# A change to a kernel

A Trainium2 kernel in raw Bass. Each change is traced through the code before it is run; then its result is given, and at the end why.

## The inputs

From the reference program:

~~~python
kernel_name = 'mk_gnn_resnorm_d4_gnn_r64_5678f9'
~~~

The reference program's inputs, by name, type and shape:

~~~text
x: float32 [100000, 64]
src: int32 [50000]
dst: int32 [50000]
edge_weight: float32 [50000]
edge_weight_n2: float32 [50000]
L0_gnn_W1_l: float32 [64, 64]
L0_gnn_b1: float32 [64]
L0_gnn_W1_r: float32 [64, 64]
L0_gnn_W2_l: float32 [64, 64]
L0_gnn_b2: float32 [64]
L0_gnn_W2_r: float32 [64, 64]
L1_gnn_W: float32 [64, 64]
L1_gnn_b: float32 [64]
L1_gnn_deg_coeff: float32 [2]
L1_gnn_coeff_param: float32 [3]
L1_gnn_scale_param: float32 [1]
L2_gnn_Wq: float32 [64, 64]
L2_gnn_Wk: float32 [64, 64]
L2_gnn_Wv: float32 [64, 64]
L3_gnn_W: float32 [128, 64]
L3_gnn_b: float32 [64]
~~~

## The kernel

This version passes the check below. Parts that the changes do not touch are left out, as marked.

~~~python
from contextlib import ExitStack
import concourse.bass as bass
from concourse import mybir
ALU = mybir.AluOpType
ACT = mybir.ActivationFunctionType
AX_X = mybir.AxisListType.X
F32 = mybir.dt.float32
I32 = mybir.dt.int32
P = 128
LANES = 125
D = 64
HEADS = 4
DH = D // HEADS
ROW2 = D + HEADS
G = 20
K = 16
SUB = 8
SKIP = 1 << 20
DMA = 16
def at(offset_ap):
    return bass.IndirectOffsetOnAxis(ap=offset_ap, axis=0)
class Memory:
    pass
class Phase(ExitStack):
    def __init__(self, nc, name):
        super().__init__()
        self.nc, self.name, self.sems = nc, name, []
    def sem(self, x):
        self.sems.append(self.nc.alloc_semaphore(self.name + x))
        return self.sems[-1]
    def sb(self, x, shape, dt=F32):
        return self.enter_context(self.nc.sbuf_tensor(self.name + x, shape, dt))
    def bank(self, x):
        return self.enter_context(self.nc.psum_tensor(self.name + x, [P, 512], F32))
    def block(self):
        return self.enter_context(self.nc.Block())
    def __exit__(self, *error):
        ended = super().__exit__(*error)
        if error[0] is None:
            self.nc.clear_and_free_semaphores(self.sems)
            self.nc.all_engine_barrier()
        return ended
def need(engine, sem, value):
    if not isinstance(value, int) or value > 0:
        engine.wait_ge(sem, value)
def rounds(engine, count, stages):
    last = max(lag for _, lag in stages)
    first = 2 + last + last % 2
    def straight(t):
        for f, lag in stages:
            if 0 <= t - lag < count:
                f(t - lag, (t - lag) % 2, (t - lag) // 2)
    assert count % 2 == 0 and count > first
    for t in range(first):
        straight(t)
    with engine.Fori(first // 2, count // 2) as i:
        for k in range(2):
            for f, lag in stages:
                f(2 * i + (k - lag), (k - lag) % 2, i + (k - lag) // 2)
    for t in range(count, count + last):
        straight(t)
def columns(dram):
    return dram.rearrange("(p t) d -> p t d", p=LANES)
def set_up(nc, m, w):
    name = "setup_"
    with Phase(nc, name) as ctx:
        sem, sb, bank = ctx.sem, ctx.sb, ctx.bank
        loaded, cleared, zeroed, zero_tile = sem("loaded"), sem("cleared"), sem("zeroed"), sem("zero_tile")
# ... lines 69 to 89 left out
        def _(sp):
            for tile, src in small:
                sp.dma_start(tile[:, :], src).then_inc(loaded, DMA)
            sp.wait_ge(cleared, 1)
            for tile, src in twice:
                sp.dma_start(tile[0:D, 0:D], src).then_inc(loaded, DMA)
                sp.dma_start(tile[D:P, D:P], src).then_inc(loaded, DMA)
            sp.dma_start(m.wqkv[0:D, 0:D], w["wq"]).then_inc(loaded, DMA)
            sp.dma_start(m.wqkv[D:P, D:2 * D], w["wk"]).then_inc(loaded, DMA)
            sp.dma_start(m.wqkv[D:P, 2 * D:3 * D], w["wv"]).then_inc(loaded, DMA)
            sp.wait_ge(zero_tile, 1)
            sums_d = m.sum_d.rearrange("(p t) d -> p (t d)", p=LANES)
            sums_s = m.sum_s.rearrange("(p t) d -> p (t d)", p=LANES)
            for i in range(16):
                sp.dma_start(sums_d[:, i * zw:(i + 1) * zw], zero[:, 0:zw]).then_inc(zeroed, DMA)
            for i in range(16):
                sp.dma_start(sums_s[:, i * zw2:(i + 1) * zw2], zero[:, 0:zw2]).then_inc(zeroed, DMA)
            sp.wait_ge(zeroed, 32 * DMA)
            sp.wait_ge(loaded, DMA * (len(small) + 2 * len(twice) + 3))
        @block.gpsimd
        def _(pool):
            for tile, _ in twice:
                pool.memset(tile[:, :], 0.0)
            pool.memset(m.wqkv[:, :], 0.0).then_inc(cleared, 1)
            pool.memset(m.ones[:, :], 1.0)
            pool.memset(zero[:, :], 0.0).then_inc(zero_tile, 1)
        @block.scalar
        def _(act):
            act.wait_ge(vec_step, 2)
            act.activation(cexp[:, :], cexp[:, :], ACT.Exp).then_inc(act_done, 1)
            act.activation(sca[:, 0:1], scp[:, :], ACT.Abs).then_inc(act_done, 1)
            act.wait_ge(act_done, 2)
            act.activation(sca[:, 1:2], sca[:, 0:1], ACT.Exp, scale=-1.0).then_inc(act_done, 1)
            act.wait_ge(act_done, 3)
            act.activation(sca[:, 2:3], sca[:, 1:2], ACT.Ln, bias=1.0).then_inc(act_done, 1)
        @block.vector
        def _(vec):
            vec.wait_ge(loaded, DMA * (len(small) + 2 * len(twice) + 3))
            vec.tensor_reduce(cmax[:, :], coef[:, :], AX_X, ALU.max).then_inc(vec_step, 1)
            vec.wait_ge(vec_step, 1)
            vec.tensor_scalar(cexp[:, :], coef[:, :], cmax[:, 0:1], None, ALU.subtract).then_inc(vec_step, 1)
            vec.wait_ge(act_done, 1)
            vec.tensor_reduce(csum[:, :], cexp[:, :], AX_X, ALU.add).then_inc(vec_step, 1)
            vec.wait_ge(vec_step, 3)
            vec.reciprocal(csum[:, :], csum[:, :]).then_inc(vec_step, 1)
            vec.wait_ge(act_done, 4)
            vec.scalar_tensor_tensor(out=scp[:, :], in0=scp[:, :], scalar=0.0, in1=sca[:, 2:3],
                                     op0=ALU.max, op1=ALU.add).then_inc(vec_step, 1)
            vec.wait_ge(vec_step, 5)
            vec.tensor_scalar(m.mix[:, :], cexp[:, :], csum[:, 0:1], scp[:, 0:1], ALU.mult, ALU.mult)
def sort_edges(nc, m, name, key_in, other_in, weights, key_out, other_out, base_out):
    E = key_in.shape[0]
# ... lines 142 to 144 left out
    W = n // P
    LW = W.bit_length() - 1
    LN_ = n.bit_length() - 1
    blocks = W // P
    full, rest = E // W, E % W
    with Phase(nc, name) as ctx:
        sem, sb, bank = ctx.sem, ctx.sb, ctx.bank
        loaded, prepared, act_done, vec_step = sem("loaded"), sem("prepared"), sem("act_done"), sem("vec_step")
# ... lines 153 to 160 left out
        ps = [ctx.enter_context(nc.psum_tensor(f"{name}ps{i}", [P, W], F32)) for i in range(3)]
# ... lines 162 to 175 left out
        def halves(ap, stride):
            v = ap.rearrange("p (a two r) -> p a two r", two=2, r=stride)
            return v[:, :, 0, :], v[:, :, 1, :]
        def halves2(ap, stride):
            v = ap.rearrange("p l (a two r) -> p l a two r", two=2, r=stride)
            return v, None
# ... lines 182 to 184 left out
        def _(sp):
            sp.wait_ge(padded, 2 + len(floats))
            for tile, src in ints + floats:
                sp.dma_start(tile[0:full, :], src[0:full * W].rearrange("(p c) -> p c", p=full)).then_inc(loaded, DMA)
                if rest:
                    sp.dma_start(tile[full:full + 1, 0:rest], src[full * W:E].rearrange("(p c) -> p c", p=1)).then_inc(loaded, DMA)
            sp.wait_ge(prepared, 2)
            outs = [(ki, key_out), (oi, other_out)] + ([(wa, base_out)] if weights else [])
            for tile, dst in outs:
                sp.dma_start(dst[0:full * W].rearrange("(p c) -> p c", p=full), tile[0:full, :]).then_inc(stored, DMA)
                if rest:
                    sp.dma_start(dst[full * W:E].rearrange("(p c) -> p c", p=1), tile[full:full + 1, 0:rest]).then_inc(stored, DMA)
            sp.wait_ge(stored, DMA * len(outs) * (2 if rest else 1))
        @block.gpsimd
        def _(pool):
            pool.memset(ki[:, :], SKIP).then_inc(padded, 1)
            pool.memset(oi[:, :], 0).then_inc(padded, 1)
            for tile, _ in floats:
                pool.memset(tile[:, :], 0.0).then_inc(padded, 1)
        n_loads = (2 + len(floats)) * (2 if rest else 1)
        @block.scalar
        def _(act):
            if weights:
                act.wait_ge(vec_step, 1)
                act.activation(az[:, :], z[:, :], ACT.Abs).then_inc(act_done, 1)
                act.wait_ge(act_done, 1)
                act.activation(az[:, :], az[:, :], ACT.Exp, scale=-1.0).then_inc(act_done, 1)
                act.wait_ge(act_done, 2)
                act.activation(az[:, :], az[:, :], ACT.Ln, bias=1.0).then_inc(act_done, 1)
            act.wait_ge(prepared, 1)
            cur, swaps, turns = 0, 0, 0
            for s in steps:
                if s[0] == "swap":
                    if swaps:
                        act.wait_ge(swapped, 3 * swaps)
                    if turns:
                        act.wait_ge(copied, turns)
                    act.copy(load[1 - cur][:, :, :], load[cur][:, :, :]).then_inc(act_done, 1)
                    cur, swaps = 1 - cur, swaps + 1
                elif s[0] == "turn":
                    turns += 1
        @block.tensor
        def _(pe):
            cur, swaps, turns, flips = 0, 0, 0, 0
            pe.wait_ge(prepared, 1)
            for s in steps:
                if s[0] == "swap":
                    cur, swaps = 1 - cur, swaps + 1
                elif s[0] == "flip":
                    flips += 1
                else:
                    pe.wait_ge(swapped, 3 * swaps)
                    if turns % 2 == 0:
                        pe.wait_ge(flipped, flips)
                    if turns:
                        pe.wait_ge(copied, turns)
                    for b in range(blocks):
                        c = slice(b * P, (b + 1) * P)
                        pe.transpose(ps[0][:, c], key[cur][:, c], m.ident[:, :])
                        pe.transpose(ps[1][:, c], load[cur][:, 0, c], m.ident[:, :])
                        t = pe.transpose(ps[2][:, c], load[cur][:, 1, c], m.ident[:, :])
                    t.then_inc(turned, 1)
                    turns += 1
        @block.vector
        def _(vec):
            vec.wait_ge(loaded, DMA * n_loads)
            if weights:
                vec.tensor_scalar(z[:, :], wb[:, :], m.deg[:, 0:1], m.deg[:, 1:2], ALU.mult, ALU.add).then_inc(vec_step, 1)
                vec.wait_ge(act_done, 3)
                vec.wait_ge(vec_step, 1)
                vec.scalar_tensor_tensor(out=z[:, :], in0=z[:, :], scalar=0.0, in1=az[:, :],
                                         op0=ALU.max, op1=ALU.add).then_inc(vec_step, 1)
                vec.wait_ge(vec_step, 2)
                vec.tensor_tensor(z[:, :], z[:, :], wa[:, :], ALU.mult).then_inc(vec_step, 1)
# ... lines 259 to 268 left out
            for s in steps:
# ... lines 270 to 299 left out
                else:
# ... lines 301 to 311 left out
                    vec.wait_ge(act_done, base_act + swaps + 1)
                    vec.wait_ge(vec_step, (4 if weights else 0) + swaps + 1)
                    for l in range(2):
                        plo, phi = halves(load[cur][:, l, :], s[1])
# ... lines 316 to 323 left out
def edge_plan(nc, m, name, key_dram, columns_f, plan, fields, carry_mask, fix_idx, fix_inv):
    EC = m.ecols
    with Phase(nc, name) as ctx:
        sem, sb, bank = ctx.sem, ctx.sb, ctx.bank
        loaded, step, turned, next_set = sem("loaded"), sem("step"), sem("turned"), sem("next_set")
        ki = sb("ki", [LANES, EC], I32)
        nxt_i, nxt = sb("nxt_i", [LANES, 1], I32), sb("nxt", [LANES, 1])
        key, same, on = sb("key", [LANES, EC]), sb("same", [LANES, EC]), sb("on", [LANES, EC])
        ones, cnt, first = sb("ones", [LANES, EC]), sb("cnt", [LANES, EC]), sb("first", [LANES, EC])
        bc = sb("bc", [LANES, LANES])
        t1, t2, t3 = sb("t1", [LANES, 1]), sb("t2", [LANES, 1]), sb("t3", [LANES, 1])
# ... lines 335 to 342 left out
        def _(sp):
            sp.dma_start(ki[:, :], lanes(key_dram)).then_inc(loaded, DMA)
            for f, (src, _) in columns_f.items():
                sp.dma_start(others[f][:, :], lanes(src)).then_inc(loaded, DMA)
            sp.wait_ge(next_set, 1)
            sp.dma_start(nxt_i[0:LANES - 1, :], lanes(key_dram)[1:LANES, 0:1],
                         allow_slow_non_contiguous=True).then_inc(loaded, DMA)
        @block.vector
        def _(vec):
            count = 0
            def did(ins):
                nonlocal count
                ins.then_inc(step, 1)
                count += 1
                vec.wait_ge(step, count)
            vec.memset(nxt_i[:, :], -1).then_inc(next_set, 1)
            vec.memset(same[:, 0:1], 0.0)
            did(vec.memset(ones[:, :], 1.0))
            vec.wait_ge(loaded, DMA * (2 + len(columns_f)))
            vec.tensor_copy(nxt[:, :], nxt_i[:, :])
            did(vec.tensor_copy(key[:, :], ki[:, :]))
            vec.tensor_tensor(same[:, 1:EC], key[:, 1:EC], key[:, 0:EC - 1], ALU.is_equal)
            vec.tensor_tensor(on[:, 0:EC - 1], key[:, 1:EC], key[:, 0:EC - 1], ALU.is_equal)
            vec.tensor_tensor(on[:, EC - 1:EC], key[:, EC - 1:EC], nxt[:, :], ALU.is_equal)
            vec.tensor_scalar(first[:, :], key[:, :], key[:, 0:1], None, ALU.is_equal)
            vec.tensor_tensor(t1[:, :], key[:, 0:1], key[:, EC - 1:EC], ALU.is_equal)
            did(vec.tensor_scalar(bc[:, :], m.ones[0:LANES, 0:LANES], key[:, 0:1], None, ALU.mult))
            vec.scalar_tensor_tensor(out=field("to"), in0=by_chunk(on), scalar=float(SKIP), in1=by_chunk(key),
                                     op0=ALU.mult, op1=ALU.add)
            vec.tensor_copy(field("same"), by_chunk(same))
            for f, tile in others.items():
                vec.tensor_copy(field(f), by_chunk(tile))
            vec.tensor_tensor_scan(cnt[:, :], same[:, :], ones[:, :], 0.0, ALU.mult, ALU.add)
            did(vec.tensor_tensor(t1[:, :], t1[:, :], on[:, EC - 1:EC], ALU.mult))
            did(vec.scalar_tensor_tensor(out=t2[:, :], in0=t1[:, :], scalar=float(SKIP), in1=key[:, 0:1],
                                         op0=ALU.mult, op1=ALU.add))
            vec.tensor_copy(fix_idx[:, :], t2[:, :])
            vec.wait_ge(turned, 1)
            did(vec.scalar_tensor_tensor(out=carry_mask[:, :], in0=psb[0:LANES, 0:LANES], scalar=key[:, EC - 1:EC],
                                         in1=m.before[:, :], op0=ALU.is_equal, op1=ALU.mult))
            vec.wait_ge(turned, 2)
            did(vec.tensor_copy(t3[:, :], psc[0:LANES, 0:1]))
            did(vec.scalar_tensor_tensor(out=cnt[:, :], in0=first[:, :], scalar=t3[:, 0:1], in1=cnt[:, :],
                                         op0=ALU.mult, op1=ALU.add))
            vec.tensor_reduce(t1[:, :], first[:, :], AX_X, ALU.add)
            did(vec.reciprocal(cnt[:, :], cnt[:, :]))
            did(vec.tensor_tensor(t1[:, :], t1[:, :], t3[:, :], ALU.add))
            if fix_inv is not None:
                vec.tensor_copy(field("inv"), by_chunk(cnt))
                did(vec.reciprocal(fix_inv[:, :], t1[:, :]))
        @block.tensor
        def _(pe):
            pe.wait_ge(step, 3)
            pe.transpose(psb[0:LANES, 0:LANES], bc[:, :], m.ident[0:LANES, 0:LANES]).then_inc(turned, 1)
            pe.wait_ge(step, 6)
            pe.matmul(psc[0:LANES, 0:1], carry_mask[:, :], cnt[:, EC - 1:EC], start=True, stop=True).then_inc(turned, 1)
def edge_phase(nc, m, name, kind, tables, plan, fields, sums, carry_mask, fix_idx, fix_inv=None):
    NCH = m.ecols // G
    NI = NCH // 2
    NF = len(fields)
    NG = fields.index("to")
    NS = NF - NG - 1
    flag = lambda f: fields.index(f) - NG - 1
    W = tables[0].shape[1]
    mean, cosine, heads = kind == "mean", kind == "cosine", kind == "heads"
    width = D if mean else ROW2
    SW = ROW2 if heads else D
    GATHERED = DMA * G * NG
    SCATTERED = DMA * G
    QC = 4
    T = G // QC
    with Phase(nc, name) as ctx:
        sem, sb, bank = ctx.sem, ctx.sb, ctx.bank
# ... lines 416 to 424 left out
        fix = sb("fix", [LANES, width])
        chain = sb("chain", [LANES, 2, G, D]) if mean else out
        source = rows if mean else out
        ps_c = bank("ps_c")
        begun = sem("begun")
        if mean:
            scaled = sem("scaled")
        else:
            step, act_math = sem("step"), sem("act_math")
            turned, turned_copied, projected, proj_copied, proj_used = sem("turned"), sem("turned_copied"), sem("projected"), sem("proj_copied"), sem("proj_used")
            projection = m.wg if cosine else m.wqkv
            PW = projection.shape[1]
            prod = sb("prod", [LANES, G, D])
            turned_rows = sb("turned_rows", [P, 2, QC * LANES])
            proj = sb("proj", [LANES, 2, G, PW])
            ps_t = [bank("ps_t0"), bank("ps_t1")]
            ps_q = [bank(f"ps_q{i}") for i in range(4)]
        if cosine:
            sq_read, biased = sem("sq_read"), sem("biased")
            sq = sb("sq", [LANES, G, 2 * D])
            dot, nrm, sim, att = sb("dot", [LANES, G]), sb("nrm", [LANES, G, 2]), sb("sim", [LANES, 2, G]), sb("att", [LANES, G])
        if heads:
            att, wts = sb("att", [LANES, G * HEADS]), sb("wts", [LANES, G * HEADS])
        block = ctx.block()
        @block.gpsimd
        def _(pool):
            def gathers(c, h, u):
                need(pool, from_ready, c + 1)
                need(pool, rows_used, c - 1)
                pool.sem_inc(begun)
                for g in range(NG):
                    for j in range(G):
                        pool.indirect_dma_start(out=rows[:, h, j, g * W:(g + 1) * W], out_offset=None,
                                                in_=tables[g], in_offset=at(idx_from[:, h, g, j:j + 1])
                                                ).then_inc(gathered[h], DMA)
            def scatters(c, h, u):
                need(pool, flags_ready, c + 1)
                if mean:
                    need(pool, scaled, c + 1)
                else:
                    need(pool, scan, G * c + G + 1)
                pool.sem_inc(begun)
                for j in range(G):
                    pool.indirect_dma_start(out=sums, out_offset=at(idx_to[:, h, j:j + 1]), in_=out[:, h, j, :],
                                            in_offset=None, bounds_check=m.nodes - 1, oob_is_err=False
                                            ).then_inc(scattered[h], DMA)
            pool.memset(fix[:, :], 0.0).then_inc(fix_clear, 1)
            rounds(pool, NCH, [(gathers, 0), (scatters, 1)])
            for h in range(2):
                pool.wait_ge(scattered[h], SCATTERED * NI)
            pool.wait_ge(fix_clear, 1)
            pool.indirect_dma_start(out=fix[:, :], out_offset=None, in_=sums, in_offset=at(fix_idx[:, 0:1]),
                                    bounds_check=m.nodes - 1, oob_is_err=False).then_inc(fix_in, DMA)
            pool.wait_ge(fixed, 1)
            pool.indirect_dma_start(out=sums, out_offset=at(fix_idx[:, 0:1]), in_=fix[:, :], in_offset=None,
                                    bounds_check=m.nodes - 1, oob_is_err=False).then_inc(fix_out, DMA)
            pool.wait_ge(fix_out, DMA)
        @block.scalar
        def _(act):
            def stage_from(c, h, u):
                need(act, gathered[h], GATHERED * u)
                act.copy(idx_from[:, h, :, :], plan[:, c, 0:NG, :]).then_inc(from_ready, 1)
            def stage_flags(c, h, u):
                need(act, scattered[h], SCATTERED * u)
                act.copy(idx_to[:, h, :], plan[:, c, NG, :])
                act.copy(flags[:, h, :, :], plan[:, c, NG + 1:NF, :]).then_inc(flags_ready, 1)
            def copy_projections(c, h, q):
                for n in (2 * q, 2 * q + 1):
                    need(act, projected, 2 * T * c + n + 1)
                    if n == 0:
                        need(act, proj_used, c - 1)
                    act.copy(proj[:, h, 2 * n:2 * n + 2, :],
                             ps_q[(2 * T * h + n) % 4][0:LANES, :].rearrange("p (a b) -> p a b", a=2)[:, :, 0:PW]
                             ).then_inc(proj_copied, 1)
            def lengths(c, h, u):
                need(act, biased, c + 1)
                need(act, sq_read, c)
                act.activation(sq[:, :, :], proj[:, h, :, :], ACT.Square).then_inc(act_math, 1)
                need(act, sq_read, c + 1)
                act.activation(nrm[:, :, :], nrm[:, :, :], ACT.Sqrt).then_inc(act_math, 1)
            def projections(c, h, u):
                for q in range(T):
                    need(act, turned, T * c + q + 1)
                    need(act, projected, 2 * (T * c + q - 1))
                    act.copy(turned_rows[:, (T * h + q) % 2, :], ps_t[(T * h + q) % 2][:, 0:QC * LANES]).then_inc(turned_copied, 1)
                    if q:
                        copy_projections(c, h, q - 1)
                copy_projections(c, h, T - 1)
            def exponentials(c, h, u):
                need(act, step, 5 * c + 3)
                act.activation(wts[:, :], att[:, :], ACT.Exp).then_inc(act_math, 1)
            own = [(projections, 0), (lengths, 0)] if cosine else [(projections, 0), (exponentials, 0)] if heads else []
            rounds(act, NCH, [(stage_from, 0), (stage_flags, 0)] + own)
        @block.tensor
        def _(pe):
            def turn(c, h, q):
                need(pe, turned_copied, T * c + q - 1)
                for r in range(QC):
                    ins = pe.transpose(ps_t[(T * h + q) % 2][:, r * LANES:(r + 1) * LANES], rows[:, h, QC * q + r, :],
                                       m.ident[0:LANES, 0:LANES])
                ins.then_inc(turned, 1)
            def project(c, h, q):
                need(pe, turned_copied, T * c + q + 1)
                for n in (2 * q, 2 * q + 1):
                    need(pe, proj_copied, 2 * T * c + n - 3)
                    for r in range(2):
                        col = (n % 2) * 2 + r
                        ins = pe.matmul(ps_q[(2 * T * h + n) % 4][0:LANES, r * 256:r * 256 + PW],
                                        turned_rows[:, (T * h + q) % 2, col * LANES:(col + 1) * LANES],
                                        projection[:, :], start=True, stop=True)
                    ins.then_inc(projected, 1)
            def project_chunk(c, h, u):
                need(pe, gathered[h], GATHERED * (u + 1))
                turn(c, h, 0)
                for q in range(1, T):
                    turn(c, h, q)
                    project(c, h, q - 1)
                need(pe, turned, T * (c + 1))
                pe.nop().then_inc(rows_used, 1)
                project(c, h, T - 1)
            if not mean:
                rounds(pe, NCH, [(project_chunk, 0)])
            pe.wait_ge(scan, G * NCH + 1)
            pe.matmul(ps_c[0:LANES, 0:SW], carry_mask[:, :], chain[:, 1, G - 1, 0:SW], start=True, stop=True).then_inc(carried, 1)
        @block.vector
        def _(vec):
            STEPS = {"mean": 0, "cosine": 8, "heads": 5}[kind]
            def messages(c, h, u):
                n = 0
                def did(ins):
                    nonlocal n
                    n += 1
                    ins.then_inc(step, 1)
                    need(vec, step, STEPS * c + n)
                if cosine:
                    wr, wc = proj[:, h, :, 0:D], proj[:, h, :, D:2 * D]
                    vec.wait_ge(proj_copied, 2 * T * (c + 1))
                    both = proj[:, h, :, :].rearrange("p g (a d) -> p (g a) d", a=2)
                    vec.tensor_tensor(both, both, m.bg[:, :].unsqueeze(1).to_broadcast([LANES, 2 * G, D]), ALU.add
                                      ).then_inc(biased, 1)
                    vec.wait_ge(biased, c + 1)
                    did(vec.tensor_tensor(prod[:, :, :], wr, wc, ALU.mult))
                    vec.tensor_reduce(dot[:, :], prod[:, :, :], AX_X, ALU.add)
                    vec.wait_ge(act_math, 2 * c + 1)
                    vec.tensor_reduce(nrm[:, :, :], sq[:, :, :].rearrange("p g (a d) -> p g a d", a=2), AX_X, ALU.add).then_inc(sq_read, 1)
                    vec.wait_ge(act_math, 2 * c + 2)
                    did(vec.tensor_tensor(att[:, :], nrm[:, :, 0], nrm[:, :, 1], ALU.mult))
                    did(vec.tensor_scalar(att[:, :], att[:, :], 1e-8, None, ALU.max))
                    did(vec.reciprocal(att[:, :], att[:, :]))
                    did(vec.tensor_tensor(dot[:, :], dot[:, :], att[:, :], ALU.mult))
                    vec.tensor_scalar(sim[:, 0, :], dot[:, :], 0.0, m.mix[:, 0:1], ALU.max, ALU.mult)
                    did(vec.tensor_scalar(sim[:, 1, :], dot[:, :], 0.0, m.mix[:, 1:2], ALU.min, ALU.mult))
                    did(vec.tensor_tensor(att[:, :], sim[:, 0, :], sim[:, 1, :], ALU.add))
                    did(vec.tensor_tensor(att[:, :], att[:, :], flags[:, h, flag("base"), :], ALU.mult))
                    need(vec, scattered[h], SCATTERED * u)
                    vec.tensor_tensor(out[:, h, :, 0:D], wc, att[:, :].unsqueeze(2).to_broadcast([LANES, G, D]), ALU.mult
                                      ).then_inc(proj_used, 1)
                    vec.wait_ge(proj_used, c + 1)
                if heads:
                    vec.wait_ge(proj_copied, 2 * T * (c + 1))
                    did(vec.tensor_tensor(prod[:, :, :], proj[:, h, :, 0:D], proj[:, h, :, D:2 * D], ALU.mult))
                    did(vec.tensor_reduce(att[:, :], prod[:, :, :].rearrange("p g (a d) -> p (g a) d", a=HEADS), AX_X, ALU.add))
                    did(vec.tensor_scalar(att[:, :], att[:, :], 10.0, -10.0, ALU.min, ALU.max))
                    vec.wait_ge(act_math, c + 1)
                    need(vec, scattered[h], SCATTERED * u)
                    did(vec.tensor_copy(out[:, h, :, D:ROW2], wts[:, :].rearrange("p (g a) -> p g a", a=HEADS)))
                    did(vec.tensor_copy(prod[:, :, :].rearrange("p g (a d) -> p (g a) d", a=HEADS),
                                        wts[:, :].unsqueeze(2).to_broadcast([LANES, G * HEADS, DH])))
                    vec.tensor_tensor(out[:, h, :, 0:D], proj[:, h, :, 2 * D:3 * D], prod[:, :, :], ALU.mult).then_inc(proj_used, 1)
                    vec.wait_ge(proj_used, c + 1)
                assert n == STEPS, n
            def chunk(c, h, u):
# ... lines 597 to 599 left out
                for j in range(G):
                    prev = chain[:, 1 - h, G - 1, 0:SW] if j == 0 else chain[:, h, j - 1, 0:SW]
                    vec.wait_ge(scan, G * c + j + 1)
                    vec.scalar_tensor_tensor(out=chain[:, h, j, 0:SW], in0=prev, scalar=flags[:, h, flag("same"), j:j + 1],
                                             in1=source[:, h, j, 0:SW], op0=ALU.mult, op1=ALU.add).then_inc(scan, 1)
                if mean:
                    vec.wait_ge(scan, G * c + G + 1)
                    vec.nop().then_inc(rows_used, 1)
                    need(vec, scattered[h], SCATTERED * u)
                    vec.tensor_tensor(out[:, h, :, :], chain[:, h, :, :],
                                      flags[:, h, flag("inv"), :].unsqueeze(2).to_broadcast([LANES, G, D]), ALU.mult
                                      ).then_inc(scaled, 1)
            if not mean:
                vec.memset(out[:, 0, :, :], 0.0)
            vec.memset(chain[:, 1, :, :], 0.0).then_inc(scan, 1)
            rounds(vec, NCH, [(chunk, 0)])
            vec.wait_ge(fix_in, DMA)
            vec.wait_ge(carried, 1)
            if mean:
                vec.scalar_tensor_tensor(out=fix[:, 0:SW], in0=ps_c[0:LANES, 0:SW], scalar=fix_inv[:, 0:1], in1=fix[:, 0:SW],
                                         op0=ALU.mult, op1=ALU.add).then_inc(fixed, 1)
            else:
                vec.tensor_tensor(fix[:, 0:SW], ps_c[0:LANES, 0:SW], fix[:, 0:SW], ALU.add).then_inc(fixed, 1)
def node_phase(nc, m, name, kind, loads, weights, bias, dst):
    NCH = m.tcols // K
    relu, unit, cosine, heads, plain = (kind == k for k in ("relu", "unit", "cosine", "heads", "plain"))
    products = not heads
    S = K // SUB
    PAIRS = SUB // 2
    ow = dst.shape[1]
    LOADED = DMA * 2
    with Phase(nc, name) as ctx:
        sem, sb, bank = ctx.sem, ctx.sb, ctx.bank
        loaded, stored = [sem("loaded0"), sem("loaded1")], [sem("stored0"), sem("stored1")]
        out_ready = sem("out_ready")
        if products:
            turned, turned_copied, multiplied, evacuated = sem("turned"), sem("turned_copied"), sem("multiplied"), sem("evacuated")
            TURNED = len(weights)
            tcp = sb("tcp", [P, 2, TURNED, PAIRS, LANES])
            ps_t = [[bank(f"ps_t{b}{e}") for e in range(TURNED)] for b in range(2)]
            ps_o = [bank("ps_o0"), bank("ps_o1")]
        tin = [sb(f"in{n}", [LANES, 2, K, t.shape[1]]) for n, t in enumerate(loads)]
        out = sb("out", [LANES, 2, K, ow])
        raw = sb("raw", [LANES, 2, K, D])
        if not relu:
            raw_ready, xs_ready, var_ready, rooted = sem("raw_ready"), sem("xs_ready"), sem("var_ready"), sem("rooted")
            rstd_ready, xn_ready, step, fin = sem("rstd_ready"), sem("xn_ready"), sem("step"), sem("fin")
            xs, xn = sb("xs", [LANES, 2, K, D]), sb("xn", [LANES, 2, K, D])
            st = sb("st", [LANES, 2, K, nc.vector.BN_STATS_DIM])
            msum, mdif, var = sb("msum", [LANES, 2, K]), sb("mdif", [LANES, K]), sb("var", [LANES, 2, K])
            rstd, shift = sb("rstd", [LANES, 2, K]), sb("shift", [LANES, 2, K])
            eps = sb("eps", [LANES, 1])
        if unit:
            x_loaded = [sem("x_loaded0"), sem("x_loaded1")]
            squared, length_sq, length, unit_ready, unit_step, scaled = sem("squared"), sem("length_sq"), sem("length"), sem("unit_ready"), sem("unit_step"), sem("scaled")
            sq, ss, rlen = sb("sq", [LANES, K, D]), sb("ss", [LANES, 2, K]), sb("rlen", [LANES, 2, K])
        if heads:
            rden, rden_step, divided = sb("rden", [LANES, 2, K * HEADS]), sem("rden_step"), sem("divided")
        block = ctx.block()
        in_cols = [columns(t) for t in loads]
        out_cols = columns(dst)
        wide = lambda t, h: t[:, h, :].unsqueeze(2).to_broadcast([LANES, K, D])
        LAG = 6 if unit else 3 if relu else 4 if heads else 5
        @block.sync
        def _(sp):
            def load(c, h, u):
                if products:
                    need(sp, turned, S * (c - 1))
                if not relu and not unit:
                    need(sp, xs_ready, c - 1)
                for t, cols in zip(tin[0:2], in_cols):
                    sp.dma_start(t[:, h, :, :], cols[:, bass.ds(c * K, K), :]).then_inc(loaded[h], DMA)
            def load_x(c, h, u):
                need(sp, xs_ready, c - 1)
                sp.dma_start(tin[2][:, h, :, :], in_cols[2][:, bass.ds(c * K, K), :]).then_inc(x_loaded[h], DMA)
            def store(c, h, u):
                need(sp, out_ready, c + 1)
                sp.dma_start(out_cols[:, bass.ds(c * K, K), :], out[:, h, :, :]).then_inc(stored[h], DMA)
            rounds(sp, NCH, [(load, 0)] + ([(load_x, 2)] if unit else []) + [(store, LAG)])
            for h in range(2):
                sp.wait_ge(stored[h], DMA * (NCH // 2))
        @block.tensor
        def _(pe):
            def turn(s):
                def stage(c, h, u):
                    need(pe, loaded[h], LOADED * (u + 1))
                    need(pe, turned_copied, S * c + s - 1)
                    for e in range(TURNED):
                        for q in range(PAIRS):
                            col = SUB * s + 2 * q
                            ins = pe.transpose(ps_t[s % 2][e][:, q * LANES:(q + 1) * LANES],
                                               tin[e][:, h, col:col + 2, :].rearrange("p a d -> p (a d)"),
                                               m.ident[0:LANES, 0:LANES])
                    ins.then_inc(turned, 1)
                return stage
            def multiply(s):
                def stage(c, h, u):
                    need(pe, turned_copied, S * c + s + 1)
                    need(pe, evacuated, S * c + s - 1)
                    for q in range(PAIRS):
                        for e in range(TURNED):
                            ins = pe.matmul(ps_o[s % 2][0:LANES, q * P:(q + 1) * P], tcp[:, s % 2, e, q, :],
                                            weights[e][:, :], start=(e == 0), stop=(e == TURNED - 1))
                    ins.then_inc(multiplied, 1)
                return stage
            if products:
                rounds(pe, NCH, [(turn(0), 0), (multiply(0), 1), (turn(1), 0), (multiply(1), 1)])
        @block.scalar
        def _(act):
            def copy_turned(s):
                def stage(c, h, u):
                    need(act, turned, S * c + s + 1)
                    need(act, multiplied, S * c + s - 1)
                    for e in range(TURNED):
                        ins = act.copy(tcp[:, s % 2, e, :, :],
                                       ps_t[s % 2][e][:, 0:PAIRS * LANES].rearrange("p (a b) -> p a b", a=PAIRS))
                    ins.then_inc(turned_copied, 1)
                return stage
            def square(c, h, u):
                need(act, raw_ready, c + 1)
                need(act, length_sq, c)
                act.activation(sq[:, :, :], raw[:, h, :, :], ACT.Square).then_inc(squared, 1)
            def root_length(c, h, u):
                need(act, length_sq, c + 1)
                act.activation(ss[:, h, :], ss[:, h, :], ACT.Sqrt).then_inc(length, 1)
            def root_variance(c, h, u):
                need(act, var_ready, c + 1)
                act.activation(var[:, h, :], var[:, h, :], ACT.Sqrt, bias=eps[:, 0:1], scale=1.0 / D).then_inc(rooted, 1)
            if relu:
                rounds(act, NCH, [(copy_turned(0), 0), (copy_turned(1), 0)])
            elif unit:
                rounds(act, NCH, [(copy_turned(0), 0), (copy_turned(1), 0), (square, 2), (root_length, 2), (root_variance, 3)])
            elif plain or cosine:
                rounds(act, NCH, [(copy_turned(0), 0), (copy_turned(1), 0), (root_variance, 2)])
            else:
                rounds(act, NCH, [(root_variance, 1)])
        @block.gpsimd
        def _(pool):
            def unit_sum(c, h, u):
                need(pool, unit_ready, c + 1)
                need(pool, x_loaded[h], DMA * (u + 1))
                need(pool, var_ready, c - 1)
                need(pool, xn_ready, c - 1)
                pool.tensor_tensor(xs[:, h, :, :], raw[:, h, :, :], wide(rlen, h), ALU.mult).then_inc(scaled, 1)
                need(pool, scaled, c + 1)
                pool.tensor_tensor(xs[:, h, :, :], xs[:, h, :, :], tin[2][:, h, :, :], ALU.add).then_inc(xs_ready, 1)
            def plain_sum(c, h, u):
                need(pool, raw_ready, c + 1)
                need(pool, var_ready, c - 1)
                need(pool, xn_ready, c - 1)
                other = tin[0][:, h, :, :] if plain else tin[1][:, h, :, 0:D]
                pool.tensor_tensor(xs[:, h, :, :], raw[:, h, :, :], other, ALU.add).then_inc(xs_ready, 1)
            def divide(c, h, u):
                need(pool, raw_ready, c + 1)
                need(pool, xs_ready, c - 1)
                pool.tensor_tensor(raw[:, h, :, :].rearrange("p k (a d) -> p k a d", a=HEADS),
                                   tin[1][:, h, :, 0:D].rearrange("p k (a d) -> p k a d", a=HEADS),
                                   rden[:, h, :].rearrange("p (k a) -> p k a", a=HEADS).unsqueeze(3).to_broadcast([LANES, K, HEADS, DH]),
                                   ALU.mult).then_inc(divided, 1)
            def normalise(c, h, u):
                need(pool, rstd_ready, c + 1)
                need(pool, out_ready, c - 1)
                pool.tensor_tensor(xn[:, h, :, :], xs[:, h, :, :], wide(rstd, h), ALU.mult).then_inc(xn_ready, 1)
            if not relu:
                first = divide if heads else plain_sum
                rounds(pool, NCH, [(normalise, 4), (unit_sum, 2)] if unit else
                       [(first, 0), (normalise, 1)] if heads else [(normalise, 3), (first, 1)])
        @block.vector
        def _(vec):
            def chain(counter, per_chunk, c):
                n = 0
                def did(ins):
                    nonlocal n
                    n += 1
                    ins.then_inc(counter, 1)
                    need(vec, counter, per_chunk * c + n)
                return did
            def evacuate(c, h, u):
                if not relu:
                    need(vec, xs_ready, c - 1)
                for s in range(S):
                    need(vec, multiplied, S * c + s + 1)
                    vec.tensor_tensor(raw[:, h, SUB * s:SUB * (s + 1), :],
                                      ps_o[s % 2][0:LANES, :].rearrange("p (a d) -> p a d", d=D),
                                      bias[:, :].unsqueeze(1).to_broadcast([LANES, SUB, D]), ALU.add).then_inc(evacuated, 1)
                need(vec, evacuated, S * (c + 1))
                if unit or plain:
                    vec.nop().then_inc(raw_ready, 1)
            def leaky(c, h, u):
                need(vec, stored[h], DMA * u)
                vec.scalar_tensor_tensor(out=out[:, h, :, :], in0=raw[:, h, :, :], scalar=0.01, in1=raw[:, h, :, :],
                                         op0=ALU.mult, op1=ALU.max).then_inc(out_ready, 1)
            def add_product(c, h, u):
                vec.scalar_tensor_tensor(out=raw[:, h, :, :], in0=raw[:, h, :, :], scalar=m.mix[:, 2:3],
                                         in1=tin[0][:, h, :, :], op0=ALU.mult, op1=ALU.add).then_inc(raw_ready, 1)
            def invert_weights(c, h, u):
                need(vec, loaded[h], LOADED * (u + 1))
                need(vec, divided, c - 1)
                vec.tensor_scalar(rden[:, h, :].rearrange("p (k a) -> p k a", a=HEADS), tin[1][:, h, :, D:ROW2], 1e-8, None,
                                  ALU.add).then_inc(rden_step, 1)
                need(vec, rden_step, c + 1)
                vec.reciprocal(rden[:, h, :], rden[:, h, :]).then_inc(raw_ready, 1)
            def add_x(c, h, u):
                need(vec, divided, c + 1)
                need(vec, xn_ready, c - 1)
                vec.tensor_tensor(xs[:, h, :, :], raw[:, h, :, :], tin[0][:, h, :, :], ALU.add).then_inc(xs_ready, 1)
            def sum_squares(c, h, u):
                need(vec, squared, c + 1)
                vec.tensor_reduce(ss[:, h, :], sq[:, :, :], AX_X, ALU.add).then_inc(length_sq, 1)
            def invert_length(c, h, u):
                need(vec, length, c + 1)
                vec.tensor_scalar(rlen[:, h, :], ss[:, h, :], 1e-12, None, ALU.max).then_inc(unit_step, 1)
                need(vec, unit_step, c + 1)
                vec.reciprocal(rlen[:, h, :], rlen[:, h, :]).then_inc(unit_ready, 1)
            def statistics(c, h, u):
                did = chain(step, 4, c)
                need(vec, xs_ready, c + 1)
                for j in range(K):
                    ins = vec.bn_stats(st[:, h, j, :], xs[:, h, j, :])
                did(ins)
                vec.tensor_tensor(msum[:, h, :], st[:, h, :, 1], st[:, h, :, 4], ALU.add)
                vec.tensor_tensor(var[:, h, :], st[:, h, :, 2], st[:, h, :, 5], ALU.add)
                did(vec.tensor_tensor(mdif[:, :], st[:, h, :, 1], st[:, h, :, 4], ALU.subtract))
                did(vec.tensor_tensor(mdif[:, :], mdif[:, :], mdif[:, :], ALU.mult))
                did(vec.scalar_tensor_tensor(out=var[:, h, :], in0=mdif[:, :], scalar=D / 4.0, in1=var[:, h, :],
                                             op0=ALU.mult, op1=ALU.add))
                vec.nop().then_inc(var_ready, 1)
            def invert_deviation(c, h, u):
                need(vec, rooted, c + 1)
                need(vec, xn_ready, c - 1)
                vec.reciprocal(rstd[:, h, :], var[:, h, :]).then_inc(fin, 1)
                need(vec, fin, c + 1)
                vec.scalar_tensor_tensor(out=shift[:, h, :], in0=msum[:, h, :], scalar=-0.5, in1=rstd[:, h, :],
                                         op0=ALU.mult, op1=ALU.mult).then_inc(rstd_ready, 1)
            def shift_out(c, h, u):
                need(vec, xn_ready, c + 1)
                need(vec, rstd_ready, c + 1)
                need(vec, stored[h], DMA * u)
                vec.tensor_tensor(out[:, h, :, :], xn[:, h, :, :], wide(shift, h),
                                  ALU.add).then_inc(out_ready, 1)
            if not relu:
                vec.memset(eps[:, :], 1e-5)
            if relu:
                rounds(vec, NCH, [(evacuate, 1), (leaky, 1)])
            if unit:
                rounds(vec, NCH, [(evacuate, 1), (invert_deviation, 4), (sum_squares, 2), (invert_length, 2), (statistics, 3),
                                  (shift_out, 4)])
            if plain:
                rounds(vec, NCH, [(evacuate, 1), (invert_deviation, 3), (statistics, 2), (shift_out, 3)])
            if cosine:
                rounds(vec, NCH, [(evacuate, 1), (add_product, 1), (invert_deviation, 3), (statistics, 2), (shift_out, 3)])
            if heads:
                rounds(vec, NCH, [(add_x, 1), (statistics, 1), (invert_weights, 0), (invert_deviation, 1), (shift_out, 2)])
def gnn_kernel(nc, w, out):
    m = Memory()
    m.nodes, m.edges = w["x"].shape[0], w["src"].shape[0]
    assert m.nodes % LANES == 0 and m.edges % LANES == 0
    m.tcols, m.ecols = m.nodes // LANES, m.edges // LANES
    assert m.tcols % (2 * K) == 0 and m.ecols % (2 * G) == 0
    NCH = m.ecols // G
    with ExitStack() as ctx:
        def dram(name, shape, dt=F32):
            return nc.dram_tensor(name, shape, dt, kind="Internal").ap()
        sb = lambda x, shape, dt=F32: ctx.enter_context(nc.sbuf_tensor(x, shape, dt))
        m.sum_d, m.sum_s = dram("sum_d", (m.nodes, D)), dram("sum_s", (m.nodes, ROW2))
        h1, x1, x2, x3 = (dram(n, (m.nodes, D)) for n in ("h1", "x1", "x2", "x3"))
        s_key, s_other, s_base = dram("s_key", (m.edges,), I32), dram("s_other", (m.edges,), I32), dram("s_base", (m.edges,))
        m.ident, m.before, m.sgn = sb("ident", [P, P]), sb("before", [LANES, LANES]), sb("sgn", [P, 8])
        m.ones = sb("ones", [P, P])
        m.deg, m.mix = sb("deg", [P, 2]), sb("mix", [LANES, 3])
        m.b1, m.b2, m.bg, m.b3 = (sb(b, [LANES, D]) for b in ("b1", "b2", "bg", "b3"))
        m.w1l, m.w1r, m.w2l, m.w2r, m.wg, m.w3x, m.w3m = (
            sb(n, [P, P]) for n in ("w1l", "w1r", "w2l", "w2r", "wg", "w3x", "w3m"))
        m.wqkv = sb("wqkv", [P, 3 * D])
        by_dst, by_src = ["from", "to", "same", "inv"], ["from_a", "from_b", "to", "same", "base"]
        plan_d = sb("plan_d", [LANES, NCH, len(by_dst), G])
        plan_s = sb("plan_s", [LANES, NCH, len(by_src), G])
        mask_d, mask_s = sb("mask_d", [LANES, LANES]), sb("mask_s", [LANES, LANES])
        fix_d, fix_s = sb("fix_d", [LANES, 1], I32), sb("fix_s", [LANES, 1], I32)
        inv_d = sb("inv_d", [LANES, 1])
        set_up(nc, m, w)
        edge_plan(nc, m, "plan_dst_", w["dst"], {"from": (w["src"], I32)}, plan_d, by_dst, mask_d, fix_d, inv_d)
        sort_edges(nc, m, "sort_src_", w["src"], w["dst"], (w["edge_weight"], w["edge_weight_n2"]), s_key, s_other, s_base)
        edge_plan(nc, m, "plan_src_", s_key, {"from_a": (s_key, I32), "from_b": (s_other, I32), "base": (s_base, F32)},
                  plan_s, by_src, mask_s, fix_s, None)
        edge_phase(nc, m, "e0_", "mean", [w["x"]], plan_d, by_dst, m.sum_d, mask_d, fix_d, inv_d)
        node_phase(nc, m, "n0_", "relu", [w["x"], m.sum_d], (m.w1r, m.w1l), m.b1, h1)
        edge_phase(nc, m, "e1_", "mean", [h1], plan_d, by_dst, m.sum_d, mask_d, fix_d, inv_d)
        node_phase(nc, m, "n1_", "unit", [h1, m.sum_d, w["x"]], (m.w2r, m.w2l), m.b2, x1)
        edge_phase(nc, m, "e2_", "cosine", [x1, x1], plan_s, by_src, m.sum_s, mask_s, fix_s)
        node_phase(nc, m, "n2_", "cosine", [x1, m.sum_s], (m.wg,), m.bg, x2)
        edge_phase(nc, m, "e3_", "heads", [x2, x2], plan_s, by_src, m.sum_s, mask_s, fix_s)
        node_phase(nc, m, "n3_", "heads", [x2, m.sum_s], None, None, x3)
        edge_phase(nc, m, "e4_", "mean", [x3], plan_d, by_dst, m.sum_d, mask_d, fix_d, inv_d)
        node_phase(nc, m, "n4_", "plain", [x3, m.sum_d], (m.w3x, m.w3m), m.b3, out)
def kernel(x, src, dst, edge_weight, edge_weight_n2, L0_gnn_W1_l, L0_gnn_b1, L0_gnn_W1_r, L0_gnn_W2_l, L0_gnn_b2,
           L0_gnn_W2_r, L1_gnn_W, L1_gnn_b, L1_gnn_deg_coeff, L1_gnn_coeff_param, L1_gnn_scale_param, L2_gnn_Wq,
# ... lines 897 to 915 left out
    w = {k: nc.dram_tensor(f"in_{k}", a.shape, mybir.dt.from_np(a.dtype), kind="ExternalInput").ap()
         for k, a in arrays.items()}
    out = nc.dram_tensor("out_0", x.shape, F32, kind="ExternalOutput").ap()
# ... lines 919 to 922 left out
~~~

## The check

Each version is built for the chip and then run in the instruction-level simulator with its race detector on. The run must end, and the outputs must be finite and agree with the reference within bounds. A version can fail by a data race, a semaphore race, a deadlock, NaN or inf, wrong values, a read of memory that it has not written, or a refusal by the build. The simulator fills memory that was never written with NaN and refuses most reads of bytes that still belong to an earlier tile.

## Change 1, to the kernel above

~~~diff
--- before.py
+++ after.py
@@ -649,6 +649,8 @@
             msum, mdif, var = sb("msum", [LANES, 2, K]), sb("mdif", [LANES, K]), sb("var", [LANES, 2, K])
             rstd, shift = sb("rstd", [LANES, 2, K]), sb("shift", [LANES, 2, K])
             eps = sb("eps", [LANES, 1])
+        if cosine:
+            prod = sb("prod", [LANES, K, D])
         if unit:
             x_loaded = [sem("x_loaded0"), sem("x_loaded1")]
             squared, length_sq, length, unit_ready, unit_step, scaled = sem("squared"), sem("length_sq"), sem("length"), sem("unit_ready"), sem("unit_step"), sem("scaled")
@@ -665,8 +667,10 @@
             def load(c, h, u):
                 if products:
                     need(sp, turned, S * (c - 1))
-                if not relu and not unit:
+                if heads:
                     need(sp, xs_ready, c - 1)
+                if plain or cosine:
+                    need(sp, raw_ready, c - 1)
                 for t, cols in zip(tin[0:2], in_cols):
                     sp.dma_start(t[:, h, :, :], cols[:, bass.ds(c * K, K), :]).then_inc(loaded[h], DMA)
             def load_x(c, h, u):
@@ -728,7 +732,7 @@
             if relu:
                 rounds(act, NCH, [(copy_turned(0), 0), (copy_turned(1), 0)])
             elif unit:
-                rounds(act, NCH, [(copy_turned(0), 0), (copy_turned(1), 0), (square, 2), (root_length, 2), (root_variance, 3)])
+                rounds(act, NCH, [(root_variance, 4), (copy_turned(0), 0), (copy_turned(1), 0), (square, 2), (root_length, 2)])
             elif plain or cosine:
                 rounds(act, NCH, [(copy_turned(0), 0), (copy_turned(1), 0), (root_variance, 2)])
             else:
@@ -743,12 +747,11 @@
                 pool.tensor_tensor(xs[:, h, :, :], raw[:, h, :, :], wide(rlen, h), ALU.mult).then_inc(scaled, 1)
                 need(pool, scaled, c + 1)
                 pool.tensor_tensor(xs[:, h, :, :], xs[:, h, :, :], tin[2][:, h, :, :], ALU.add).then_inc(xs_ready, 1)
-            def plain_sum(c, h, u):
-                need(pool, raw_ready, c + 1)
-                need(pool, var_ready, c - 1)
-                need(pool, xn_ready, c - 1)
-                other = tin[0][:, h, :, :] if plain else tin[1][:, h, :, 0:D]
-                pool.tensor_tensor(xs[:, h, :, :], raw[:, h, :, :], other, ALU.add).then_inc(xs_ready, 1)
+            def first_sum(c, h, u):
+                need(pool, loaded[h], LOADED * (u + 1))
+                need(pool, xs_ready, c - 1)
+                other = bias[:, :].unsqueeze(1).to_broadcast([LANES, K, D]) if plain else tin[1][:, h, :, 0:D]
+                pool.tensor_tensor(raw[:, h, :, :], tin[0][:, h, :, :], other, ALU.add).then_inc(raw_ready, 1)
             def divide(c, h, u):
                 need(pool, raw_ready, c + 1)
                 need(pool, xs_ready, c - 1)
@@ -761,9 +764,8 @@
                 need(pool, out_ready, c - 1)
                 pool.tensor_tensor(xn[:, h, :, :], xs[:, h, :, :], wide(rstd, h), ALU.mult).then_inc(xn_ready, 1)
             if not relu:
-                first = divide if heads else plain_sum
                 rounds(pool, NCH, [(normalise, 4), (unit_sum, 2)] if unit else
-                       [(first, 0), (normalise, 1)] if heads else [(normalise, 3), (first, 1)])
+                       [(divide, 0), (normalise, 1)] if heads else [(first_sum, 0), (normalise, 3)])
         @block.vector
         def _(vec):
             def chain(counter, per_chunk, c):
@@ -775,23 +777,30 @@
                     need(vec, counter, per_chunk * c + n)
                 return did
             def evacuate(c, h, u):
-                if not relu:
+                if unit:
                     need(vec, xs_ready, c - 1)
+                if plain or cosine:
+                    need(vec, raw_ready, c + 1)
+                if plain:
+                    need(vec, xn_ready, c - 1)
                 for s in range(S):
                     need(vec, multiplied, S * c + s + 1)
-                    vec.tensor_tensor(raw[:, h, SUB * s:SUB * (s + 1), :],
-                                      ps_o[s % 2][0:LANES, :].rearrange("p (a d) -> p a d", d=D),
-                                      bias[:, :].unsqueeze(1).to_broadcast([LANES, SUB, D]), ALU.add).then_inc(evacuated, 1)
+                    cols = slice(SUB * s, SUB * (s + 1))
+                    target = xs[:, h, cols, :] if plain else prod[:, cols, :] if cosine else raw[:, h, cols, :]
+                    other = raw[:, h, cols, :] if plain else bias[:, :].unsqueeze(1).to_broadcast([LANES, SUB, D])
+                    vec.tensor_tensor(target, ps_o[s % 2][0:LANES, :].rearrange("p (a d) -> p a d", d=D), other, ALU.add
+                                      ).then_inc(evacuated, 1)
                 need(vec, evacuated, S * (c + 1))
                 if unit or plain:
-                    vec.nop().then_inc(raw_ready, 1)
+                    vec.nop().then_inc(raw_ready if unit else xs_ready, 1)
             def leaky(c, h, u):
                 need(vec, stored[h], DMA * u)
                 vec.scalar_tensor_tensor(out=out[:, h, :, :], in0=raw[:, h, :, :], scalar=0.01, in1=raw[:, h, :, :],
                                          op0=ALU.mult, op1=ALU.max).then_inc(out_ready, 1)
             def add_product(c, h, u):
-                vec.scalar_tensor_tensor(out=raw[:, h, :, :], in0=raw[:, h, :, :], scalar=m.mix[:, 2:3],
-                                         in1=tin[0][:, h, :, :], op0=ALU.mult, op1=ALU.add).then_inc(raw_ready, 1)
+                need(vec, xn_ready, c - 1)
+                vec.scalar_tensor_tensor(out=xs[:, h, :, :], in0=prod[:, :, :], scalar=m.mix[:, 2:3],
+                                         in1=raw[:, h, :, :], op0=ALU.mult, op1=ALU.add).then_inc(xs_ready, 1)
             def invert_weights(c, h, u):
                 need(vec, loaded[h], LOADED * (u + 1))
                 need(vec, divided, c - 1)
~~~

### Trace

**Step 1. Hunks in order.**
- Setup of `node_phase`: adds `prod` `[LANES, K, D]`, single-buffered, for cosine. It costs 16·64·4 = 4096 bytes per partition.
- `load` on the sync queue: the wait on `xs_ready` stays for heads. Plain and cosine now wait on `raw_ready` at `c - 1`.
- Scalar, unit: `root_variance` moves to lag 4 and to the front of the list.
- Pool: `plain_sum` becomes `first_sum`, which reads `tin[0]` and `tin[1]` or `bias`, writes `raw[:, h]` and increments `raw_ready`.
- Pool order for plain and cosine: `(first_sum, 0), (normalise, 3)`. Heads keeps `divide` and `normalise`.
- Vector `evacuate`: the target is `xs` (plain), `prod` (cosine) or `raw` (unit, relu), with new waits on `raw_ready` and, for plain, `xn_ready`. Its nop increments `xs_ready` for plain.
- Vector `add_product`: new wait on `xn_ready`; it reads `prod` and `raw`, writes `xs` and increments `xs_ready`.

**Step 2. The unit phase, n1, which runs before any cosine phase.** Can the scalar queue, with `root_variance` first at lag 4, block itself? In scalar round t, `root_variance(t-4)` waits for `var_ready` t-3, which `statistics(t-4)` supplies in vector round t-1. That round needs `rooted` for chunk t-5, from scalar round t-1, and `length` for chunk t-3, also from scalar round t-1. Both lie in an earlier scalar round.

In vector round t, `invert_deviation(t-4)` needs `rooted` t-3, now the first item of scalar round t. `root_length(t-2)` comes later on scalar and needs `sum_squares(t-2)`, which follows `invert_deviation(t-4)` on vector. The chain therefore runs forward.

At t=4: `statistics(0)` ran in vector round 3, `root_variance(0)` is the first scalar item, and `invert_deviation(0)` then proceeds. Halves of `var` also hold: `statistics(2)` in round 5 rewrites `var[:, 0]` after `invert_deviation(0)` in round 4 waited on `fin`. The loop bound is `first = 2 + 4 + 0 = 6`, the same as with lag 3. Unit closes.

**Step 3. Loads and `first_sum`.** Can `load(c)` overwrite a half still being read? `load(2)` waits for `turned` S·1 = 2 and `raw_ready` 1, so PE and `first_sum(0)` are both finished with half 0. In cosine, `first_sum` takes over both the old vector read of `tin[0]` and the Pool read of `tin[1]`, so the single counter covers them.

`first_sum(c)` waits `LOADED * (u + 1)`: 32 for chunks 0 and 1, 64 for chunk 2. That is two complete DMAs of 16 each. The third pair on one half cannot begin before `first_sum` has passed, so an early partial count cannot satisfy the wait. The DMA page of the Trainium skill warns that only the full count means data landed, and the full count is what is awaited.

**Step 4. Operand legality and arithmetic.** `first_sum` has only SBUF operands, so the ban on Pool reaching PSUM is respected. `evacuate` for plain has one PSUM and one SBUF tensor input, within the one-PSUM-input rule of the PSUM page. Cosine computes (ps + b)·mix + (tin0 + tin1), and plain computes ps + (tin0 + b): the same sums regrouped. `prod` is written by both `evacuate` slices before `need(vec, evacuated, S * (c + 1))`, and then read.

**Step 5. Reuse of `raw`.** `first_sum(2)` waits for `xs_ready` 1. In cosine, `add_product(0)` gives that after reading `raw[:, 0]`; in plain, the nop gives it after the `evacuated` wait. The half is free by then.

**Step 6. Reuse of `xs`, cosine, by hand.** The vector list is unchanged: `[(evacuate, 1), (add_product, 1), (invert_deviation, 3), (statistics, 2), (shift_out, 3)]`. The last lag is 3, so `first` = 6 and rounds 0 to 5 are straight.
- Round 1: `evacuate(0)`, `add_product(0)`; c-1 = -1, no wait.
- Round 2: `evacuate(1)`, `add_product(1)`; c-1 = 0, no wait. Then `statistics(0)` gives `var_ready` 1.
- Round 3: `evacuate(2)`, then `add_product(2)`, which issues `need(vec, xn_ready, c - 1)`, that is `xn_ready` >= 1.

Who supplies `xn_ready` 1? Only `normalise(0)`, whose first line is `need(pool, rstd_ready, c + 1)`, that is 1. Who supplies `rstd_ready` 1? Only `invert_deviation(0)` on vector, which has lag 3 and sits in round 3 after `add_product(2)`. The vector queue is strict FIFO, so `invert_deviation(0)` cannot start while the wait ahead of it blocks. Vector waits for Pool, and Pool waits for a later vector instruction.

**Step 7. Can anything break that ring?** In the old code the `xn_ready` wait stood on Pool, in `plain_sum(2)` in round 3, after `normalise(0)` on that same queue; vector was free to reach `invert_deviation(0)`. Moving the wait to vector places it ahead of the producer. Pool's `first_sum(3)` precedes `normalise(0)` and needs `xs_ready` 2, which `add_product(1)` gave in round 2, so Pool does reach `normalise(0)` and stops there. Scalar can finish `root_variance(0)`, but that increments only `rooted`. No other line increments `xn_ready` or `rstd_ready`.

**Step 8. The plain phase.** `evacuate(2)` likewise waits for `xn_ready` 1 in vector round 3, before `invert_deviation(0)`. The same ring exists there, though n2 comes earlier.

**Step 9. Anything sooner in n2?** `evacuate(1)` rewrites the single `prod` after `add_product(0)` read it, without a semaphore. Both are on one in-order vector queue, and the write follows the read; `evacuate(c+2)` stands in the same relation to `leaky(c)` on `raw` in relu. The vector page's drain warning concerns reads after writes, so it does not settle this case; it remains a small possibility of a race report.

**Step 10. Forecast.** The ring in round 3 of n2 holds on every schedule: `add_product(2)` waits on `normalise(0)`, which waits on `invert_deviation(0)`, queued behind `add_product(2)`. The run should stop there. The `prod` reuse is a lesser, uncertain candidate. The left-out lines do not bear on this ring.

Verdict before the run: it deadlocks (chance of passing: 2 in 100).

### Result

The version failed with a data race.

~~~text
RaceCondition: Single-core race (core 0)
WRITE(n2_prod) without proper synchronization with prior op READ(n2_prod) which is DVE instruction #4198, but this WRITE is only synchronized with DVE instructions through #4197.
Prior Instruction I-9418 : DVE TensorScalarPtr wait:S[n2_evacuated]>=2 out=[dt.float32@n2_xs_set:[[2048, 125], [1, 1024]]] in=[dt.float32@n2_prod_set:[[1024, 125], [1, 1024]], dt.float32@mix_set+2:[[3, 125], [1, 1]], dt.float32@n2_raw_set:[[2048, 125], [1, 1024]]] op0=AluOpType.mult reverse0=False op1=AluOpType.add reverse1=False apply_transpose=False is_tensor_scalar_addr=False is_scalar_tensor_tensor=True is_tensor_tensor_scan=False negate_second_output=False  update:S[n2_xs_ready]++1
Current Instruction I-9421 : DVE TensorTensor wait:S[n2_multiplied]>=3 out=[dt.float32@n2_prod_set:[[1024, 125], [1, 512]]] in=[dt.float32@n2_ps_o0_set:[[512, 125], [1, 512]], dt.float32@bg_set:[[64, 125], [0, 8], [1, 64]]] op=AluOpType.add  update:S[n2_evacuated]++1
~~~

## Trying a fix

Step 9 names this fault: WRITE(n2_prod), I-9421, follows add_product's read #4198, I-9418, with synchronization only through #4197. Cosine `evacuate(c)` must wait for `xs_ready` c. Steps 6 and 8 name the ring behind it; `invert_deviation` must precede the `xn_ready` waits in both lists.

~~~diff
--- before.py
+++ after.py
@@ -784,4 +784,6 @@
                 if plain:
                     need(vec, xn_ready, c - 1)
+                if cosine:
+                    need(vec, xs_ready, c)
                 for s in range(S):
                     need(vec, multiplied, S * c + s + 1)
@@ -855,7 +857,7 @@
                                   (shift_out, 4)])
             if plain:
-                rounds(vec, NCH, [(evacuate, 1), (invert_deviation, 3), (statistics, 2), (shift_out, 3)])
+                rounds(vec, NCH, [(invert_deviation, 3), (evacuate, 1), (statistics, 2), (shift_out, 3)])
             if cosine:
-                rounds(vec, NCH, [(evacuate, 1), (add_product, 1), (invert_deviation, 3), (statistics, 2), (shift_out, 3)])
+                rounds(vec, NCH, [(invert_deviation, 3), (evacuate, 1), (add_product, 1), (statistics, 2), (shift_out, 3)])
             if heads:
                 rounds(vec, NCH, [(add_x, 1), (statistics, 1), (invert_weights, 0), (invert_deviation, 1), (shift_out, 2)])
~~~

The `xs_ready` wait completes the old `prod` read before its overwrite. In vector round t, `invert_deviation(t-3)` now releases `normalise(t-3)` before `xs` for chunk t-1 is written. Its `rooted` count comes from scalar round t-1, so no backward wait appears. Lags, loop bounds and storage stay the same. The main risk is a race in the new order of plain or cosine that the first stop concealed; the traced halves appear covered. Chance of passing: 90 in 100.

The patched version passed the check.

The patched version, not run on a chip, passed; the `xs_ready` wait cures the `prod` fault, and the list order goes with a ring no run showed. No hunk ran alone. "Cosine `evacuate(c)` must wait for `xs_ready` c" is too strong: a two-half `prod` would also place a completed chunk between uses. By the printed list, from c = 2 on the `step` waits of `statistics(c-2)` stand between `add_product(c-1)` and `evacuate(c)` and already cover the read, so the new wait matters at `evacuate(1)`, the pair of the message. There it gives up issuing the write before `add_product(0)` completes; the regrouped sums stay.

## Why change 1 failed

By the message, queue order on DVE is not synchronization: here the write needs a wait or an explicit drain that covers completion of the earlier read. Before the change the products went to the two halves of `raw`, and `need(vec, xs_ready, c - 1)` stood ahead of the rewrite. The ring's rule comes from the code: a wait cannot be met by work queued behind it. No run here shows whether a chip would be harmed.

The trace in hindsight. Step 9 found the pair but took issue order for completion order and left only "a small possibility of a race report". Listing the waits of `evacuate(1)`, `raw_ready` >= 2 and `multiplied` >= 3, shows none that `add_product(0)` feeds.

Its comparison with `leaky` was false too: in relu, `evacuate(c+1)` with its `need(vec, evacuated, S * (c + 1))` stands between `leaky(c)` and `evacuate(c+2)`, and likely covers the older read. `prod` has no chunk between.

Step 6 walked round 2 without asking about `prod`, and step 10 ranked a round 3 stop above a round 2 conflict. The deadlock of the verdict was not reached, as the race came first.

The ring of steps 6 to 8 still follows from the code. The patched version lacks it, since `invert_deviation` stands first in both lists.

To carry over. When a change routes each chunk through a new single-copy buffer on one VectorE queue, check that, ahead of the next chunk's first write, the queue has an explicit drain or a wait from which completion of the previous chunk's last read follows, such as a wait for the increment of that read or of a later VectorE compute instruction. Check the first rounds by themselves, since the stages whose waits cover the pair later may not have begun. Place a fault by the round in which it is first met before ranking it.
